# A change to a kernel

A Trainium2 kernel in raw Bass. Each change is traced through the code before it is run; then its result is given, and at the end why.

## The inputs

From the reference program:

~~~python
kernel_name = 'mk_hybrid_d1_jaxref_r4_1c4de5'
~~~

The reference program's inputs, by name, type and shape:

~~~text
L0_attn_a_x: float32 [1, 2048, 512]
L0_attn_a_w_project: float32 [1536, 512]
L0_attn_a_w_out: float32 [512, 512]
L0_attn_b_time_decay: float32 [512]
L0_attn_b_time_first: float32 [512]
L0_attn_b_time_mix_k: float32 [1, 1, 512]
L0_attn_b_time_mix_v: float32 [1, 1, 512]
L0_attn_b_time_mix_r: float32 [1, 1, 512]
L0_attn_b_key_w: float32 [512, 512]
L0_attn_b_value_w: float32 [512, 512]
L0_attn_b_receptance_w: float32 [512, 512]
L0_attn_b_output_w: float32 [512, 512]
L0_ffn_gate_w: float32 [512, 32]
L0_ffn_w_gate: float32 [32, 512, 352]
L0_ffn_w_up: float32 [32, 512, 352]
L0_ffn_w_down: float32 [32, 352, 512]
L0_ffn_sw_gate: float32 [512, 704]
L0_ffn_sw_up: float32 [512, 704]
L0_ffn_sw_down: float32 [704, 512]
~~~

## The kernel

This version passes the check below. Parts that the changes do not touch are left out, as marked.

~~~python
from contextlib import ExitStack
import numpy as np
import concourse.bass as bass
from concourse import mybir
F32 = mybir.dt.float32
F32R = mybir.dt.float32r
BF16 = mybir.dt.bfloat16
I32 = mybir.dt.int32
U32 = mybir.dt.uint32
ALU = mybir.AluOpType
ACT = mybir.ActivationFunctionType
AX = mybir.AxisListType
P = 128
T = 2048
D = 512
KD = D // P
NT = T // P
BT = 4
NB = NT // BT
BW = BT * P
NH = 16
HD = D // NH
EPS = 1e-5
MASKED = -1e30
LOWEST = -3e38
class Chain:
    def __init__(self, eng, sem):
        self.eng, self.sem, self.n = eng, sem, 0
    def step(self, instruction):
        instruction.then_inc(self.sem, 1)
        self.n += 1
    def wait(self):
        self.eng.wait_ge(self.sem, self.n)
    def link(self, instruction):
        self.step(instruction)
        self.wait()
# ... lines 37 to 39 left out
    def sem(self, name):
        self.sems.append(self.nc.alloc_semaphore(name=name))
        return self.sems[-1]
# ... lines 43 to 53 left out
        self.stats = scope.enter_context(nc.sbuf_tensor(f"{name}_stats", [P, n_blocks, BT, 6], F32))
        self.mean_var = scope.enter_context(nc.sbuf_tensor(f"{name}_mean_var", [P, n_blocks, BT, 2], F32))
        self.var = scope.enter_context(nc.sbuf_tensor(f"{name}_var", [P, n_blocks, BT], F32))
# ... lines 57 to 60 left out
        self.var_ready = k.sem(f"{name}_var_ready")
        self.std_ready = k.sem(f"{name}_std_ready")
    def vector_stats(self, chain, b, x):
        v = chain.eng
        for t in range(BT):
            chain.step(v.bn_stats(self.stats[:, b, t, :], x[:, t, :]))
        chain.wait()
        for t in range(BT):
            chain.step(v.bn_aggr(self.mean_var[:, b, t, :], self.stats[:, b, t, :]))
        chain.wait()
        v.tensor_scalar(self.var[:, b, :], self.mean_var[:, b, :, 1], EPS, None, ALU.add).then_inc(self.var_ready, 1)
    def scalar_root(self, act, b):
        act.wait_ge(self.var_ready, b + 1)
        act.activation(self.std[:, b, :], self.var[:, b, :], ACT.Sqrt).then_inc(self.std_ready, 1)
# ... lines 75 to 82 left out
    def vector_normalize(self, v, b, t, out, x):
        return v.tensor_scalar(out, x, self.mean_var[:, b, t, 0:1], self.rstd[:, b, t:t + 1],
                               ALU.subtract, ALU.mult)
# ... lines 86 to 93 left out
        def sb(name, shape, dt=F32):
            return s.enter_context(nc.sbuf_tensor(name, shape, dt))
# ... lines 96 to 104 left out
        norm = Norm(k, "a_norm", s)
        p_turn = s.enter_context(nc.psum_tensor("a_p_turn", [P, 2, BW], F32))
        p_mm = s.enter_context(nc.psum_tensor("a_p_mm", [P, 4, BW], F32))
        x_in_sem = [k.sem(f"a_x_loaded{b}") for b in range(NB)]
        w_loaded = k.sem("a_w_loaded")
        blank = k.sem("a_blank")
        ident_ready = k.sem("a_ident_ready")
        steps = k.sem("a_vector_steps")
        normed = k.sem("a_normed")
        turned = k.sem("a_turned")
        xT_hi_ready, xT_lo_ready = k.sem("a_xT_hi_ready"), k.sem("a_xT_lo_ready")
        w_hi_ready, w_lo_ready = k.sem("a_w_hi_ready"), k.sem("a_w_lo_ready")
        product = k.sem("a_product")
# ... lines 118 to 182 left out
                def normalize(b):
                    v.wait_ge(x_in_sem[b], 16)
                    norm.vector_stats(chain, b, x_in[:, b * BT:(b + 1) * BT, :])
                    norm.vector_rstd(chain, b)
                    for t in range(BT):
                        norm.vector_normalize(v, b, t, x_in[:, b * BT + t, :], x_in[:, b * BT + t, :]).then_inc(normed, 1)
# ... lines 189 to 216 left out
                def turn(b, c):
                    n = b * KD + c
                    if c == 0:
                        pe.wait_ge(normed, (b + 1) * BT)
                    if n >= 2:
                        pe.wait_ge(xT_lo_ready, n - 1)
                    for t in range(BT):
                        m = pe.transpose(p_turn[:, n % 2, t * P:(t + 1) * P], x_in[:, b * BT + t, c * P:(c + 1) * P], ident)
                    m.then_inc(turned, 1)
# ... lines 226 to 253 left out
def stage_attention(k, ident, values, qk_hi, qk_lo, shift_rows, heads_out):
# ... lines 255 to 261 left out
    steps = [(j, kt) for j in range(NB) for kt in range((j + 1) * BT)]
    row_steps = [(t, c) for j in range(NB) for t in range(j * BT, (j + 1) * BT) for c in range(j + 1)]
    last_step = [m for m, (j, kt) in enumerate(steps) if kt == (j + 1) * BT - 1]
    NSTEP = len(steps)
    assert len(row_steps) == NSTEP
    NPROB, NCOL, NROWB = 4, 2, 2
    LAG, LEAD = 2, 22
# ... lines 269 to 276 left out
    with ExitStack() as s:
        def sb(name, shape, dt=F32):
            return s.enter_context(nc.sbuf_tensor(name, shape, dt))
# ... lines 280 to 296 left out
        p_out = s.enter_context(nc.psum_tensor("b_p_out", [P, BW], F32))
        p_turn = s.enter_context(nc.psum_tensor("b_p_turn", [P, BW], F32))
# ... lines 299 to 334 left out
        with nc.Block() as block:
# ... lines 336 to 484 left out
            def _(pe):
# ... lines 486 to 540 left out
                def pair(n, i, next_loads):
# ... lines 542 to 548 left out
                    for m in range(NSTEP):
# ... lines 550 to 566 left out
                        if m in shift_at and not (shift_at[m][1] and is_last(n)):
                            j, ahead = shift_at[m]
# ... lines 569 to 580 left out
def stage_attn_out(k, x, wo, ident, heads, resid):
    nc = k.nc
    with ExitStack() as s:
        def sb(name, shape, dt=F32):
            return s.enter_context(nc.sbuf_tensor(name, shape, dt))
        w = sb("c_w", [P, KD, D])
        heads_t = sb("c_heads_t", [P, 2, KD, P])
        p_turn = s.enter_context(nc.psum_tensor("c_p_turn", [P, 2, KD, P], F32))
        p_mm = s.enter_context(nc.psum_tensor("c_p_mm", [P, 2, D], F32))
        x_loaded, w_loaded = k.sem("c_x_loaded"), k.sem("c_w_loaded")
        turned, turned_copied = k.sem("c_turned"), k.sem("c_turned_copied")
        product, added = k.sem("c_product"), k.sem("c_added")
        with nc.Block() as block:
# ... lines 594 to 611 left out
            def _(pe):
                def turn(t):
                    if t >= 2:
                        pe.wait_ge(turned_copied, t - 1)
                    for c in range(KD):
                        m = pe.transpose(p_turn[:, t % 2, c, :], heads[:, t, c * P:(c + 1) * P], ident)
                    m.then_inc(turned, 1)
# ... lines 619 to 653 left out
class Dispatch:
    def __init__(self, k, scope, name):
        def sb(what, shape, dt):
            return scope.enter_context(k.nc.sbuf_tensor(f"{name}_{what}", shape, dt))
# ... lines 658 to 665 left out
def stage_router(k, name, ident, resid, gate_w, shared_up, shared_down, xn_rows, acc_rows, disp):
# ... lines 667 to 671 left out
    with ExitStack() as s:
        def sb(what, shape, dt=F32):
            return s.enter_context(nc.sbuf_tensor(f"{name}_{what}", shape, dt))
        xn = sb("xn", [P, 2 * BT, D])
# ... lines 676 to 681 left out
        norm = Norm(k, f"{name}_norm", s)
# ... lines 683 to 688 left out
        top = sb("top", [P, NT, 8])
# ... lines 690 to 732 left out
        p_mm = s.enter_context(nc.psum_tensor(f"{name}_p_mm", [P, 4, BW], F32))
# ... lines 734 to 737 left out
        with ExitStack() as early:
            def sb_early(what, shape, dt=F32):
                return early.enter_context(nc.sbuf_tensor(f"{name}_{what}", shape, dt))
# ... lines 741 to 752 left out
        def sem(what):
            return k.sem(f"{name}_{what}")
# ... lines 755 to 757 left out
        consts, pool_steps, steps = sem("consts"), sem("pool_steps"), sem("vector_steps")
        normed, turned, xTf_ready, logits_done, logits_read = sem("normed"), sem("turned"), sem("xTf_ready"), sem("logits_done"), sem("logits_read")
        group_done, xT_hi_ready, xT_lo_ready = sem("group_done"), sem("xT_hi_ready"), sem("xT_lo_ready")
        top_ready, exp_ready = sem("top_ready"), sem("exp_ready")
# ... lines 762 to 779 left out
        with nc.Block() as block:
# ... lines 781 to 809 left out
            def _(pool):
# ... lines 811 to 832 left out
                def row_hots(i, g):
                    for n in range(*hots_at.get((i, g), (0, 0))):
                        kk, t = hots[n]
# ... lines 836 to 900 left out
            def _(v):
# ... lines 902 to 924 left out
                def tile_hots(i, g):
                    for n in range(*hots_at.get((i, g), (0, 0))):
                        kk, t = hots[n]
# ... lines 928 to 1029 left out
                def left_over(modulus):
                    scaled, shift = (171.0, 9) if modulus == 3 else (1.0, 1)
# ... lines 1032 to 1078 left out
            def _(pe):
# ... lines 1080 to 1104 left out
                def turn(i):
                    slot = ORDER[i] % 2
                    if ORDER[i] < 2:
                        pe.wait_ge(xn_reloaded[slot], 16)
                    for c in range(KD):
                        q = i * PER + c
                        wait_bank(q)
                        for t in range(BT):
                            m = pe.transpose(p_mm[:, q % 4, t * P:(t + 1) * P], xn[:, slot * BT + t, c * P:(c + 1) * P], ident)
                        m.then_inc(group_done, 1)
# ... lines 1115 to 1179 left out
def stage_experts(k, name, ident, weights, xn_rows, acc_rows, disp):
    nc = k.nc
    with ExitStack() as s:
        def sb(what, shape, dt=F32):
            return s.enter_context(nc.sbuf_tensor(f"{name}_{what}", shape, dt))
        NROWS, NY = 6, 3
# ... lines 1186 to 1197 left out
        p_turn = s.enter_context(nc.psum_tensor(f"{name}_p_turn", [P, KD, P], F32))
# ... lines 1199 to 1202 left out
        def sem(what):
            return k.sem(f"{name}_{what}")
        consts, loaded = sem("consts"), sem("loaded")
        gathered = [sem(f"gathered{i}") for i in range(NROWS)]
        turned, rows_hi_ready, rows_lo_ready = sem("turned"), sem("rows_hi_ready"), sem("rows_lo_ready")
# ... lines 1208 to 1210 left out
        tiles_done, y_ready, y_free, added = sem("tiles_done"), sem("y_ready"), sem("y_free"), sem("added")
# ... lines 1212 to 1222 left out
        with nc.Block() as block:
# ... lines 1224 to 1237 left out
            def _(pool):
# ... lines 1239 to 1258 left out
                with pool.Fori(0, MAX_TURNS) as r:
                    with pool.If(r < n_turns):
                        for q in range(PER_TURN):
                            t = in_turn(r, q)
                            pool.wait_ge(turned, t - 1)
                            pool.sem_inc(gather_order, 1)
                            gather(t + AHEAD, (2 + q + AHEAD) % NROWS)
                            add(t, (2 + q) % NROWS, (2 + q) % NY)
                for i in range(NROWS):
                    pool.wait_ge(gathered[i], (n_turns + 1) * 16)
                    pool.sem_inc(gather_order, 1)
                pool.wait_ge(added, (n_turns * PER_TURN + 2) * 16)
                pool.sem_inc(add_order, 1)
            @block.scalar
            def _(act):
                def copy_rows(t, i):
                    act.wait_ge(turned, t + 1)
                    act.activation(rows_hi[:, i, :, :], p_turn[:], ACT.Copy).then_inc(rows_hi_ready, 1)
# ... lines 1277 to 1279 left out
                def split_next(t):
# ... lines 1281 to 1284 left out
                    act.sem_inc(hi_free, 1)
                    act.wait_ge(split_done, FIRST_PIECES + t)
                    act.sem_inc(hi_free, 1)
                    if not isinstance(t, int):
                        act.wait_ge(tiles_done, t - 1)
                        act.sem_inc(hi_free, 1)
                    act.activation(hi[:, bass.ds(place, PIECE)], raw[:, bass.ds(source, PIECE)], ACT.Copy).then_inc(split_hi_ready, 1)
                def copy_hidden(t, i):
                    act.wait_ge(hidden_turned, t + 1)
                    act.activation(hidden_hi[:, i, :, :], p_hid[:], ACT.Copy).then_inc(hidden_hi_ready, 1)
                def scale_y(t, i, n):
                    act.wait_ge(tiles_done, t + 1)
                    act.wait_ge(y_free, t + 1)
                    act.activation(y[:, n, :], p_y[:, i, :], ACT.Copy, scale=disp.row_weights[:, bass.ds(t, 1)]).then_inc(y_ready, 1)
# ... lines 1299 to 1301 left out
                for piece in range(2):
                    act.activation(hi[:, piece * PIECE:(piece + 1) * PIECE], raw[:, piece * PIECE:(piece + 1) * PIECE], ACT.Copy).then_inc(split_hi_ready, 1)
                copy_rows(1, 1)
                act.wait_ge(loaded, 32)
                act.activation(hi[:, WORDS:WORDS + PIECE], raw[:, WORDS:WORDS + PIECE], ACT.Copy).then_inc(split_hi_ready, 1)
# ... lines 1307 to 1324 left out
            def _(v):
                def rest_of_rows(t, i):
                    v.wait_ge(rows_hi_ready, t + 1)
                    v.tensor_tensor(rows_lo[:, i, :, :], p_turn[:], rows_hi[:, i, :, :].bitcast(F32), ALU.subtract).then_inc(rows_lo_ready, 1)
                def multiply(t, i):
                    v.wait_ge(gate_ready, t + 1)
                    v.wait_ge(products_ready, 2 * t + 2)
                    v.tensor_tensor(hidden[:, i, 0:M], gate[:, i, :], p_up[:, i, 0:M], ALU.mult).then_inc(hidden_ready, 1)
                def rest_of_piece(t):
# ... lines 1334 to 1336 left out
                    v.tensor_tensor(lo[:, bass.ds(place, PIECE)], raw[:, bass.ds(source, PIECE)], hi[:, bass.ds(place, PIECE)].bitcast(F32),
                                    ALU.subtract).then_inc(split_done, 1)
                def rest_of_hidden(t, i):
                    v.wait_ge(hidden_hi_ready, t + 1)
                    v.tensor_tensor(hidden_lo[:, i, :, :], p_hid[:], hidden_hi[:, i, :, :].bitcast(F32), ALU.subtract).then_inc(hidden_lo_ready, 1)
                def next_ids(t, i):
                    v.wait_ge(added, (t - 1) * 16)
                    v.sem_inc(ids_free, 1)
# ... lines 1345 to 1350 left out
                for n, at in enumerate((0, PIECE)):
                    v.wait_ge(split_hi_ready, n + 1)
                    v.tensor_tensor(lo[:, at:at + PIECE], raw[:, at:at + PIECE], hi[:, at:at + PIECE].bitcast(F32), ALU.subtract).then_inc(split_done, 1)
                rest_of_rows(1, 1)
                v.wait_ge(split_hi_ready, FIRST_PIECES)
                v.tensor_tensor(lo[:, WORDS:WORDS + PIECE], raw[:, WORDS:WORDS + PIECE], hi[:, WORDS:WORDS + PIECE].bitcast(F32), ALU.subtract).then_inc(split_done, 1)
# ... lines 1357 to 1371 left out
            def _(pe):
                def turn_rows(n, i, count):
# ... lines 1374 to 1376 left out
                    m.then_inc(turned, 1)
# ... lines 1378 to 1386 left out
                def turn_hidden(t, i):
                    pe.wait_ge(hidden_ready, t + 1)
                    for c in range(MC):
                        m = pe.transpose(p_hid[:, c, :], hidden[:, i, c * P:(c + 1) * P], ident)
                    m.then_inc(hidden_turned, 1)
                def down(t, i, at):
                    pe.wait_ge(hidden_lo_ready, t + 1)
                    parts = [(c, x, w) for c in range(MC) for x, w in ((hidden_hi, hi), (hidden_hi, lo), (hidden_lo, hi))]
                    for n, (c, x, w) in enumerate(parts):
                        z = P if c < MC - 1 else MTAIL
                        m = pe.matmul(p_y[:, i, :], x[0:z, i, c, :], w[0:z, bass.ds(at + UP + c * D, D)],
# ... lines 1398 to 1413 left out
                turn_rows(3, 1, 1)
                with pe.Fori(0, MAX_TURNS) as r:
                    with pe.If(r < n_turns):
                        for q in range(PER_TURN):
                            t, i = in_turn(r, q), q % 2
                            up(t, i, where(t))
                            down(t - 1, 1 - i, where(t - 1))
                            turn_hidden(t, i)
                            pe.wait_ge(rows_lo_ready, t + 2)
                            turn_rows((4 + q) % NROWS, i, r + (4 + q) // NROWS + 1)
                down(n_turns * PER_TURN + 1, 1, where(n_turns * PER_TURN + 1))
NEG = -1e38
# ... lines 1426 to 1706 stand in the diff
    a = {n: np.asarray(inputs["L0_ffn_" + n]) for n in ("gate_w", "w_gate", "w_up", "w_down", "sw_gate", "sw_up", "sw_down")}
    pair = np.stack([a["w_gate"], a["w_up"]], 2)
    pair = pair.reshape(E, KD, P, 2 * M).transpose(0, 2, 1, 3)
    down = np.pad(a["w_down"], ((0, 0), (0, MC * P - M), (0, 0)))
    down = down.reshape(E, MC, P, D).transpose(0, 2, 1, 3).reshape(E, P, MC * D)
    whole = np.stack([a["sw_gate"][:, :FULL * P].reshape(D, FULL, P), a["sw_up"][:, :FULL * P].reshape(D, FULL, P)], 2)
    shared = np.concatenate([whole.reshape(D, 2 * FULL * P), a["sw_gate"][:, FULL * P:], a["sw_up"][:, FULL * P:]], 1)
    return {
        "gate_w": on_partitions(a["gate_w"]),
        "sup": on_partitions(shared),
        "sdown": np.ascontiguousarray(a["sw_down"]),
        "experts": np.ascontiguousarray(np.concatenate([pair.reshape(E, P, UP), down], 2)),
    }
def lay_rwkv(inputs):
# ... lines 1721 to 1723 left out
    return {
        "mixes": np.ascontiguousarray(np.stack([column(a["time_mix_" + n]) for n in "kvr"], 1)),
        "decay": np.ascontiguousarray(column(a["time_decay"])),
        "first": np.ascontiguousarray(column(a["time_first"])),
        "wkvr": np.ascontiguousarray(np.stack([on_partitions(a[n].T) for n in ("key_w", "value_w", "receptance_w")], 1)),
        "wout": on_partitions(a["output_w"].T),
    }
OPERANDS = ["x", "w_project", "w_attn_out", "gate_w", "shared_up", "shared_down", "expert_weights",
            "mixes", "decay", "first", "w_kvr", "w_rwkv_out"]
def build(nc, x, w_project, w_attn_out, gate_w, shared_up, shared_down, expert_weights,
          mixes, decay, first, w_kvr, w_rwkv_out, out):
    x2, out2 = x.rearrange("b t d -> (b t) d"), out.rearrange("b t d -> (b t) d")
    with ExitStack() as ctx:
        k = Kernel(nc)
        qk_hi, qk_lo = k.dram("qk_hi", [2 * D, T]), k.dram("qk_lo", [2 * D, T])
        shift_rows = k.dram("shift_rows", [2, 2 * BW])
        ident = ctx.enter_context(nc.sbuf_tensor("ident", [P, P], F32))[:]
        def layer(n, fill):
            xn_rows, acc_rows = k.dram(f"xn_rows{n}", [ROWS, D]), k.dram(f"acc_rows{n}", [ROWS, D])
            with ExitStack() as s:
                disp = Dispatch(k, s, f"disp{n}")
                with ExitStack() as r:
                    resid = r.enter_context(nc.sbuf_tensor(f"resid{n}", [P, NT, D], F32))
# ... lines 1747 to 1774 left out
        out_stored = k.sem("out_stored")
        with nc.Block() as block:
            @block.sync
            def _(sp):
                sp.dma_start(out2, second_rows).then_inc(out_stored, 16)
                sp.wait_ge(out_stored, 16)
# ... lines 1781 to 1803 left out
~~~

## The check

Each version is built for the chip and then run in the instruction-level simulator with its race detector on. The run must end, and the outputs must be finite and agree with the reference within bounds. A version can fail by a data race, a semaphore race, a deadlock, NaN or inf, wrong values, a read of memory that it has not written, or a refusal by the build. The simulator fills memory that was never written with NaN and refuses most reads of bytes that still belong to an earlier tile.

## Change 1, to the kernel above

~~~diff
--- before.py
+++ after.py
@@ -1426,281 +1426,334 @@
 def stage_rwkv(k, ident, x_rows, mixes, decay, first, w_kvr, w_out, out_rows):
     nc = k.nc
     K_, V_, R_ = range(3)
+    PP_, BB_, AA_ = range(3)
+    UNITS = NB * KD
+    NV, NY = 3, 4
     with ExitStack() as s:
         def sb(what, shape, dt=F32):
             return s.enter_context(nc.sbuf_tensor(f"r_{what}", shape, dt))
-        xn = sb("xn", [P, BT, D])
-        xT = sb("xT", [P, 2, KD, BW + 1])
-        NMIX = 3
-        mixed = sb("mixed", [P, NMIX, KD, BW])
+        xn = sb("xn", [P, 2, BT, D])
+        xT = sb("xT", [P, KD, BW + 1])
+        mixed = sb("mixed", [P, 2, 3, KD, BW])
+        shifted = sb("shifted", [P, KD, BW])
         wkvr = sb("wkvr", [P, 3, KD, D])
         wo = sb("wo", [P, KD, D])
         mix = sb("mix", [P, 3, KD])
         mix1 = sb("mix1", [P, 3, KD])
         w = sb("w", [P, KD])
+        w_neg = sb("w_neg", [P, KD])
         u = sb("u", [P, KD])
-        kvr = sb("kvr", [P, 3, 2, KD, BW])
-        pp = sb("pp", [P, KD, BW + 1])
-        aa = sb("aa", [P, KD, BW + 1])
-        bb = sb("bb", [P, KD, BW + 1])
-        keep = sb("keep", [P, KD, BW])
-        take = sb("take", [P, KD, BW])
-        ev = sb("ev", [P, KD, BW])
-        peak = sb("peak", [P, KD, BW])
-        e1 = sb("e1", [P, KD, BW])
-        e2 = sb("e2", [P, KD, BW])
-        x_add = sb("x_add", [P, 2, D])
+        u_neg = sb("u_neg", [P, KD])
+        kk = sb("k", [P, 2, BW])
+        vv = sb("v", [P, NV, BW])
+        er = sb("er", [P, NV, BW])
+        delta = sb("delta", [P, 2, BW])
+        kt = sb("kt", [P, 2, 2, BW])
+        e = sb("e", [P, NV, 2, BW])
+        ev = sb("ev", [P, 2, BW])
+        top = sb("top", [P, 2, BW])
+        below = sb("below", [P, BW])
+        y = sb("y", [P, NY, BW])
+        state = sb("state", [P, 3, KD, BW + 1])
+        x_add = sb("x_add", [P, BT, D])
         norm = Norm(k, "r_norm", s)
-        p_turn = s.enter_context(nc.psum_tensor("r_p_turn", [P, 2, BW], F32))
-        p_mm = s.enter_context(nc.psum_tensor("r_p_mm", [P, 4, BW], F32))
-        p_out = s.enter_context(nc.psum_tensor("r_p_out", [P, 2, D], F32))
+        p_turn = s.enter_context(nc.psum_tensor("r_p_turn", [P, BW], F32))
+        p_mm = s.enter_context(nc.psum_tensor("r_p_mm", [P, 3, BW], F32))
+        p_out = s.enter_context(nc.psum_tensor("r_p_out", [P, BT, D], F32))
         def sem(what):
             return k.sem(f"r_{what}")
-        x_loaded, vec_loaded, w_loaded, wo_loaded = sem("x_loaded"), sem("vec_loaded"), sem("w_loaded"), sem("wo_loaded")
-        steps, w_exp, normed, turned, xT_ready = sem("vector_steps"), sem("w_exp"), sem("normed"), sem("turned"), sem("xT_ready")
+        x_first = [sem(f"x_first{t}") for t in range(BT)]
+        x_loaded = [sem(f"x_loaded{i}") for i in range(2)]
+        w_loaded = [sem(f"w_loaded{j}") for j in range(3)]
+        vec_loaded, wo_loaded = sem("vec_loaded"), sem("wo_loaded")
+        steps, act_steps, pool_steps = sem("vector_steps"), sem("scalar_steps"), sem("pool_steps")
+        w_exp, vec_ready = sem("w_exp"), sem("vec_ready")
+        normed, turned, xT_ready = sem("normed"), sem("turned"), sem("xT_ready")
         scaled, mixed_ready, product, copied = sem("scaled"), sem("mixed_ready"), sem("product"), sem("copied")
-        pp_ready, keep_exponent, peak_ready = sem("pp_ready"), sem("keep_exponent"), sem("peak_ready")
-        take_exponent, e1_exponent, e2_exponent, ev_ready, weights_ready, e_ready = sem("take_exponent"), sem("e1_exponent"), sem("e2_exponent"), sem("ev_ready"), sem("weights_ready"), sem("e_ready")
-        scans_done, fraction_ready, y_ready, pool_steps = sem("scans_done"), sem("fraction_ready"), sem("y_ready"), sem("pool_steps")
-        out_ready, out_added = sem("out_ready"), sem("out_added")
-        x_add_loaded = [sem(f"x_add_loaded{i}") for i in range(2)]
-        out_stored = [sem(f"out_stored{i}") for i in range(2)]
+        delta_ready, kt_ready, e_ready, ev_ready = sem("delta_ready"), sem("kt_ready"), sem("e_ready"), sem("ev_ready")
+        scans_done, top_ready, y_ready, y_used, out_ready, out_added = sem("scans_done"), sem("top_ready"), sem("y_ready"), sem("y_used"), sem("out_ready"), sem("out_added")
+        x_add_loaded = [sem(f"x_add_loaded{t}") for t in range(BT)]
+        out_stored = [sem(f"out_stored{t}") for t in range(BT)]
         x_tiles, out_tiles = rows(x_rows), rows(out_rows)
-        NPROD = 3 * KD
         with nc.Block() as block:
             @block.sync
             def _(sp):
-                def load_x(b):
-                    sp.dma_start(xn[:], x_tiles[:, b * BT:(b + 1) * BT, :]).then_inc(x_loaded, 16)
-                load_x(0)
+                for t in range(BT):
+                    sp.dma_start(xn[:, 0, t, :], x_tiles[:, t, :]).then_inc(x_first[t], 16)
                 sp.dma_start(mix[:], mixes).then_inc(vec_loaded, 16)
                 sp.dma_start(w[:], decay).then_inc(vec_loaded, 16)
                 sp.dma_start(u[:], first).then_inc(vec_loaded, 16)
-                sp.dma_start(wkvr[:], w_kvr).then_inc(w_loaded, 16)
+                for j in range(3):
+                    sp.dma_start(wkvr[:, j, :, :], w_kvr[:, j, :, :]).then_inc(w_loaded[j], 16)
+                sp.dma_start(xn[:, 1, :, :], x_tiles[:, BT:2 * BT, :]).then_inc(x_loaded[1], 16)
                 sp.dma_start(wo[:], w_out).then_inc(wo_loaded, 16)
-                for b in range(1, NB):
-                    sp.wait_ge(turned, b * KD)
-                    load_x(b)
-                for t in range(NT):
-                    if t >= 2:
-                        sp.wait_ge(out_stored[t % 2], 16 * (t // 2))
-                    sp.dma_start(x_add[:, t % 2, :], x_tiles[:, t, :]).then_inc(x_add_loaded[t % 2], 16)
-                    sp.wait_ge(out_added, t + 1)
-                    sp.dma_start(out_tiles[:, t, :], x_add[:, t % 2, :]).then_inc(out_stored[t % 2], 16)
-                for i in range(2):
-                    sp.wait_ge(out_stored[i], 16 * NT // 2)
+                for t in range(BT):
+                    sp.dma_start(x_add[:, t, :], x_tiles[:, t, :]).then_inc(x_add_loaded[t], 16)
+                for b in range(2, NB):
+                    sp.wait_ge(turned, (b - 1) * BT)
+                    sp.dma_start(xn[:, b % 2, :, :], x_tiles[:, b * BT:(b + 1) * BT, :]).then_inc(x_loaded[b % 2], 16)
+                for b in range(NB):
+                    for t in range(BT):
+                        sp.wait_ge(out_added, b * BT + t + 1)
+                        sp.dma_start(out_tiles[:, b * BT + t, :], x_add[:, t, :]).then_inc(out_stored[t], 16)
+                    for t in range(BT):
+                        sp.wait_ge(out_stored[t], 16 * (b + 1))
+                        if b + 1 < NB:
+                            sp.dma_start(x_add[:, t, :], x_tiles[:, (b + 1) * BT + t, :]).then_inc(x_add_loaded[t], 16)
             @block.gpsimd
             def _(pool):
                 chain = Chain(pool, pool_steps)
-                for b in range(NB):
-                    kb, vb = kvr[:, K_, b % 2], kvr[:, V_, b % 2]
-                    pool.wait_ge(pp_ready, (b + 1) * KD)
-                    pool.tensor_tensor(take[:], kb, pp[:, :, 1:BW + 1], ALU.subtract).then_inc(take_exponent, 1)
-                    pool.wait_ge(peak_ready, (b + 1) * KD)
-                    if b >= 1:
-                        pool.wait_ge(y_ready, b)
-                    pool.tensor_tensor(e2[:], kb, peak[:], ALU.subtract).then_inc(e2_exponent, 1)
-                    pool.wait_ge(weights_ready, 2 * (b + 1))
-                    pool.wait_ge(copied, b * NPROD + 2 * KD)
-                    pool.tensor_tensor(ev[:], take[:], vb, ALU.mult).then_inc(ev_ready, 1)
-                    pool.wait_ge(scans_done, (b + 1) * 2 * KD)
-                    pool.wait_ge(e_ready, (b + 1) * (KD + 1))
-                    chain.step(pool.tensor_tensor(keep[:], e1[:], aa[:, :, 0:BW], ALU.mult))
-                    chain.step(pool.tensor_tensor(ev[:], e2[:], vb, ALU.mult))
+                def fraction_top(n):
+                    c = n % KD
+                    pool.wait_ge(e_ready, n + 1)
+                    chain.step(pool.tensor_tensor(vv[:, n % NV, :], e[:, n % NV, 1, :], vv[:, n % NV, :], ALU.mult))
+                    pool.wait_ge(scans_done, 2 * (n + 1))
+                    if n >= 2:
+                        pool.wait_ge(y_ready, n - 1)
+                    chain.step(pool.tensor_tensor(top[:, n % 2, :], e[:, n % NV, 0, :], state[:, AA_, c, 0:BW], ALU.mult))
                     chain.wait()
-                    pool.tensor_tensor(keep[:], keep[:], ev[:], ALU.add).then_inc(fraction_ready, 1)
+                    pool.tensor_tensor(top[:, n % 2, :], top[:, n % 2, :], vv[:, n % NV, :], ALU.add).then_inc(top_ready, 1)
+                for n in range(UNITS):
+                    if n >= 1:
+                        fraction_top(n - 1)
+                    pool.wait_ge(kt_ready, n + 1)
+                    pool.wait_ge(copied, 3 * n + V_ + 1)
+                    if n >= 2:
+                        pool.wait_ge(scans_done, 2 * (n - 1))
+                    chain.link(pool.tensor_tensor(ev[:, n % 2, :], kt[:, n % 2, 1, :], vv[:, n % NV, :], ALU.mult))
+                    pool.sem_inc(ev_ready, 1)
+                fraction_top(UNITS - 1)
             @block.scalar
             def _(act):
-                def scale_mixes(b, j):
-                    n = b * 3 + j
-                    act.wait_ge(xT_ready, (b + 1) * (KD + 1))
-                    if n >= NMIX:
-                        act.wait_ge(product, (n - NMIX + 1) * KD)
+                chain = Chain(act, act_steps)
+                def copy_rows(b, t):
+                    if t == 0 and b >= 1:
+                        act.wait_ge(scaled, 3 * KD + (b - 1) * 6 * KD)
+                        act.wait_ge(mixed_ready, 3)
+                        chain.link(act.activation(xT[:, :, 0:1], xT[:, :, BW:BW + 1], ACT.Copy))
+                    act.wait_ge(turned, b * BT + t + 1)
+                    src = p_out[:, t, :] if b == 0 else p_turn[:]
+                    act.activation(xT[:, :, 1 + t * P:1 + (t + 1) * P], src.rearrange("p (c t) -> p c t", c=KD), ACT.Copy).then_inc(xT_ready, 1)
+                def scale_rows(b, j):
+                    act.wait_ge(xT_ready, (b + 1) * BT)
+                    if b >= 2:
+                        act.wait_ge(product, (b - 1) * KD * 3)
                     for c in range(KD):
-                        act.activation(mixed[:, n % NMIX, c, :], xT[:, b % 2, c, 1:BW + 1], ACT.Copy,
-                                       scale=mix[:, j, c:c + 1]).then_inc(scaled, 1)
-                def copy_products(b, j):
+                        act.activation(mixed[:, b % 2, j, c, :], xT[:, c, 1:BW + 1], ACT.Copy, scale=mix[:, j, c:c + 1]).then_inc(scaled, 1)
+                def scale_shifted(b, j):
+                    if b * 3 + j > 3:
+                        act.wait_ge(mixed_ready, b * 3 + j)
                     for c in range(KD):
-                        n = b * NPROD + j * KD + c
-                        act.wait_ge(product, n + 1)
-                        if b >= 2 and c == 0:
-                            act.wait_ge(*((e2_exponent, b - 1), (fraction_ready, b - 1), (out_ready, (b - 1) * BT))[j])
-                        act.activation(kvr[:, j, b % 2, c, :], p_mm[:, n % 4, :], ACT.Exp if j == R_ else ACT.Copy,
-                                       scale=-1.0 if j == R_ else 1.0).then_inc(copied, 1)
-                def weights(b):
-                    act.wait_ge(keep_exponent, (b + 1) * KD)
-                    act.activation(keep[:], keep[:], ACT.Exp).then_inc(weights_ready, 1)
-                    act.wait_ge(take_exponent, b + 1)
-                    act.activation(take[:], take[:], ACT.Exp).then_inc(weights_ready, 1)
-                def e_weights(b):
-                    act.wait_ge(e1_exponent, b + 1)
-                    act.activation(e1[:], e1[:], ACT.Exp).then_inc(e_ready, 1)
-                    act.wait_ge(e2_exponent, b + 1)
-                    for c in range(KD):
-                        act.activation(e2[:, c, :], e2[:, c, :], ACT.Exp, bias=u[:, c:c + 1]).then_inc(e_ready, 1)
+                        act.activation(shifted[:, c, :], xT[:, c, 0:BW], ACT.Copy, scale=mix1[:, j, c:c + 1]).then_inc(scaled, 1)
+                def copy_product(n, j):
+                    act.wait_ge(product, 3 * n + j + 1)
+                    if j == K_:
+                        if n >= 2:
+                            act.wait_ge(delta_ready, n - 1)
+                        act.activation(kk[:, n % 2, :], p_mm[:, j, :], ACT.Copy).then_inc(copied, 1)
+                    elif j == V_:
+                        if n >= NV:
+                            act.wait_ge(top_ready, n - NV + 1)
+                        act.activation(vv[:, n % NV, :], p_mm[:, j, :], ACT.Copy).then_inc(copied, 1)
+                    else:
+                        if n >= NV:
+                            act.wait_ge(y_ready, n - NV + 1)
+                        act.activation(er[:, n % NV, :], p_mm[:, j, :], ACT.Exp, scale=-1.0).then_inc(copied, 1)
+                def keep_take(n):
+                    c = n % KD
+                    act.wait_ge(delta_ready, n + 1)
+                    if n >= 2:
+                        act.wait_ge(scans_done, 2 * (n - 1))
+                    chain.step(act.activation(kt[:, n % 2, 0, :], delta[:, n % 2, :], ACT.Relu, bias=w_neg[:, c:c + 1]))
+                    chain.link(act.activation(kt[:, n % 2, 1, :], delta[:, n % 2, :], ACT.Relu, bias=w[:, c:c + 1], scale=-1.0))
+                    act.activation(kt[:, n % 2, :, :], kt[:, n % 2, :, :], ACT.Exp, scale=-1.0).then_inc(kt_ready, 1)
+                def past_now(n):
+                    c = n % KD
+                    if n >= NV:
+                        act.wait_ge(y_ready, n - NV + 1)
+                    chain.step(act.activation(e[:, n % NV, 0, :], delta[:, n % 2, :], ACT.Relu, bias=u[:, c:c + 1]))
+                    chain.link(act.activation(e[:, n % NV, 1, :], delta[:, n % 2, :], ACT.Relu, bias=u_neg[:, c:c + 1], scale=-1.0))
+                    act.activation(e[:, n % NV, :, :], e[:, n % NV, :, :], ACT.Exp, scale=-1.0).then_inc(e_ready, 1)
                 norm.scalar_root(act, 0)
                 act.wait_ge(vec_loaded, 48)
-                act.activation(w[:], w[:], ACT.Exp).then_inc(w_exp, 1)
-                scale_mixes(0, K_)
-                scale_mixes(0, V_)
-                for b in range(NB + 1):
-                    if b < NB:
-                        scale_mixes(b, R_)
-                    if b + 1 < NB:
-                        norm.scalar_root(act, b + 1)
-                    if b < NB:
-                        copy_products(b, K_)
-                    if b >= 1:
-                        weights(b - 1)
-                    if b < NB:
-                        copy_products(b, V_)
-                        if b + 1 < NB:
-                            scale_mixes(b + 1, K_)
-                    if b >= 1:
-                        e_weights(b - 1)
-                    if b < NB:
-                        copy_products(b, R_)
-                        if b + 1 < NB:
-                            scale_mixes(b + 1, V_)
+                act.activation(w_neg[:], w[:], ACT.Exp).then_inc(w_exp, 1)
+                for t in range(BT):
+                    copy_rows(0, t)
+                for j in range(3):
+                    scale_rows(0, j)
+                norm.scalar_root(act, 1)
+                act.wait_ge(vec_ready, 3)
+                for n in range(UNITS):
+                    b, c = n // KD, n % KD
+                    ahead = b + 1 < NB
+                    copy_product(n, K_)
+                    if ahead and c < 2:
+                        copy_rows(b + 1, 2 * c)
+                    if ahead and c >= 2:
+                        scale_rows(b + 1, c - 1)
+                    keep_take(n)
+                    copy_product(n, V_)
+                    if ahead and c < 2:
+                        copy_rows(b + 1, 2 * c + 1)
+                    if ahead and c == 1:
+                        scale_rows(b + 1, 0)
+                    if ahead and c >= 1:
+                        scale_shifted(b + 1, c - 1)
+                    past_now(n)
+                    copy_product(n, R_)
+                    if b + 2 < NB and c == 2:
+                        norm.scalar_root(act, b + 2)
             @block.vector
             def _(v):
                 chain = Chain(v, steps)
-                def front(b):
-                    v.wait_ge(x_loaded, 16 * (b + 1))
-                    norm.vector_stats(chain, b, xn[:])
+                def normalize(b):
                     norm.vector_rstd(chain, b)
                     for t in range(BT):
-                        norm.vector_normalize(v, b, t, xn[:, t, :], xn[:, t, :]).then_inc(normed, 1)
+                        norm.vector_normalize(v, b, t, xn[:, b % 2, t, :], xn[:, b % 2, t, :]).then_inc(normed, 1)
+                def stats(b):
+                    v.wait_ge(x_loaded[b % 2], 16 * (b // 2 + b % 2))
+                    norm.vector_stats(chain, b, xn[:, b % 2, :, :])
+                def finish_mix(b, j):
                     if b == 0:
-                        v.memset(xT[:, 0, :, 0:1], 0.0).then_inc(xT_ready, 1)
+                        for c in range(KD):
+                            v.wait_ge(scaled, j * KD + c + 1)
+                            chain.step(v.scalar_tensor_tensor(mixed[:, 0, j, c, :], xT[:, c, 0:BW], mix1[:, j, c:c + 1], mixed[:, 0, j, c, :], ALU.mult, ALU.add))
+                        chain.wait()
+                        v.sem_inc(mixed_ready, 1)
                     else:
-                        v.tensor_copy(xT[:, b % 2, :, 0:1], xT[:, (b - 1) % 2, :, BW:BW + 1]).then_inc(xT_ready, 1)
-                    for c in range(KD):
-                        n = b * KD + c
-                        v.wait_ge(turned, n + 1)
-                        v.tensor_copy(xT[:, b % 2, c, 1:BW + 1], p_turn[:, n % 2, :]).then_inc(xT_ready, 1)
-                def finish_mix(b, j):
-                    n = b * 3 + j
-                    for c in range(KD):
-                        v.wait_ge(scaled, n * KD + c + 1)
-                        v.scalar_tensor_tensor(mixed[:, n % NMIX, c, :], xT[:, b % 2, c, 0:BW], mix1[:, j, c:c + 1],
-                                               mixed[:, n % NMIX, c, :], ALU.mult, ALU.add).then_inc(mixed_ready, 1)
-                def recurrence_1(b):
-                    kb = kvr[:, K_, b % 2]
-                    if b == 0:
-                        chain.step(v.memset(pp[:, :, 0:1], NEG))
-                        chain.step(v.memset(aa[:, :, 0:1], 0.0))
-                        chain.step(v.memset(bb[:, :, 0:1], 0.0))
-                    else:
-                        v.wait_ge(fraction_ready, b)
-                        for carry in (pp, aa, bb):
-                            chain.step(v.tensor_copy(carry[:, :, 0:1], carry[:, :, BW:BW + 1]))
-                    chain.wait()
-                    v.wait_ge(copied, b * NPROD + KD)
-                    for c in range(KD):
-                        v.tensor_tensor_scan(pp[:, c, 1:BW + 1], w[:, c:c + 1].to_broadcast([P, BW]), kb[:, c, :], pp[:, c, 0:1],
-                                             ALU.add, ALU.max).then_inc(pp_ready, 1)
-                    v.wait_ge(pp_ready, (b + 1) * KD)
-                    if b >= 1:
-                        v.wait_ge(y_ready, b)
-                    for c in range(KD):
-                        v.scalar_tensor_tensor(peak[:, c, :], kb[:, c, :], u[:, c:c + 1], pp[:, c, 0:BW], ALU.add, ALU.max).then_inc(peak_ready, 1)
-                    for c in range(KD):
-                        v.scalar_tensor_tensor(keep[:, c, :], pp[:, c, 0:BW], w[:, c:c + 1], pp[:, c, 1:BW + 1], ALU.add, ALU.subtract).then_inc(keep_exponent, 1)
-                    v.wait_ge(peak_ready, (b + 1) * KD)
-                    v.tensor_tensor(e1[:], pp[:, :, 0:BW], peak[:], ALU.subtract).then_inc(e1_exponent, 1)
-                def recurrence_2(b):
-                    v.wait_ge(weights_ready, 2 * (b + 1))
-                    for c in range(KD):
-                        v.tensor_tensor_scan(bb[:, c, 1:BW + 1], keep[:, c, :], take[:, c, :], bb[:, c, 0:1], ALU.mult, ALU.add).then_inc(scans_done, 1)
-                    v.wait_ge(ev_ready, b + 1)
-                    for c in range(KD):
-                        v.tensor_tensor_scan(aa[:, c, 1:BW + 1], keep[:, c, :], ev[:, c, :], aa[:, c, 0:1], ALU.mult, ALU.add).then_inc(scans_done, 1)
-                def recurrence_3(b):
-                    v.wait_ge(scans_done, (2 * b + 1) * KD)
-                    v.wait_ge(e_ready, (b + 1) * (KD + 1))
-                    v.wait_ge(e2_exponent, b + 1)
-                    chain.link(v.tensor_tensor(peak[:], e1[:], bb[:, :, 0:BW], ALU.mult))
-                    chain.link(v.tensor_tensor(peak[:], peak[:], e2[:], ALU.add))
-                    v.wait_ge(copied, (b + 1) * NPROD)
-                    chain.link(v.scalar_tensor_tensor(peak[:], kvr[:, R_, b % 2], 1.0, peak[:], ALU.add, ALU.mult))
-                    chain.link(v.reciprocal(peak[:], peak[:]))
-                    v.wait_ge(fraction_ready, b + 1)
-                    v.tensor_tensor(kvr[:, R_, b % 2], keep[:], peak[:], ALU.mult).then_inc(y_ready, 1)
+                        v.wait_ge(scaled, 3 * KD + ((b - 1) * 3 + j + 1) * 2 * KD)
+                        v.tensor_tensor(mixed[:, b % 2, j, :, :], mixed[:, b % 2, j, :, :], shifted[:], ALU.add).then_inc(mixed_ready, 1)
+                def advance_peak(n):
+                    c = n % KD
+                    v.wait_ge(copied, 3 * n + K_ + 1)
+                    chain.link(v.tensor_tensor_scan(state[:, PP_, c, 1:BW + 1], w[:, c:c + 1].to_broadcast([P, BW]), kk[:, n % 2, :], state[:, PP_, c, 0:1], ALU.add, ALU.max))
+                    if n >= 2:
+                        v.wait_ge(e_ready, n - 1)
+                    v.tensor_tensor(delta[:, n % 2, :], kk[:, n % 2, :], state[:, PP_, c, 0:BW], ALU.subtract).then_inc(delta_ready, 1)
+                def sums(n):
+                    c = n % KD
+                    v.wait_ge(kt_ready, n + 1)
+                    v.tensor_tensor_scan(state[:, BB_, c, 1:BW + 1], kt[:, n % 2, 0, :], kt[:, n % 2, 1, :], state[:, BB_, c, 0:1], ALU.mult, ALU.add).then_inc(scans_done, 1)
+                    v.wait_ge(ev_ready, n + 1)
+                    v.tensor_tensor_scan(state[:, AA_, c, 1:BW + 1], kt[:, n % 2, 0, :], ev[:, n % 2, :], state[:, AA_, c, 0:1], ALU.mult, ALU.add).then_inc(scans_done, 1)
+                def fraction(n):
+                    c = n % KD
+                    v.wait_ge(scans_done, 2 * n + 1)
+                    v.wait_ge(e_ready, n + 1)
+                    chain.link(v.tensor_tensor(below[:], e[:, n % NV, 0, :], state[:, BB_, c, 0:BW], ALU.mult))
+                    chain.link(v.tensor_tensor(below[:], below[:], e[:, n % NV, 1, :], ALU.add))
+                    v.wait_ge(copied, 3 * n + R_ + 1)
+                    chain.link(v.scalar_tensor_tensor(below[:], er[:, n % NV, :], 1.0, below[:], ALU.add, ALU.mult))
+                    chain.link(v.reciprocal(below[:], below[:]))
+                    v.wait_ge(top_ready, n + 1)
+                    if n >= NY:
+                        v.wait_ge(y_used, n - NY + 1)
+                    v.tensor_tensor(y[:, n % NY, :], top[:, n % 2, :], below[:], ALU.mult).then_inc(y_ready, 1)
+                    v.wait_ge(y_ready, n + 1)
+                    if n + KD < UNITS:
+                        v.wait_ge(scans_done, 2 * n + 2)
+                        v.wait_ge(delta_ready, n + 1)
+                        chain.link(v.tensor_copy(state[:, :, c, 0:1], state[:, :, c, BW:BW + 1]))
                 def add_out(b):
-                    for t in range(b * BT, (b + 1) * BT):
-                        v.wait_ge(out_ready, t + 1)
-                        v.wait_ge(x_add_loaded[t % 2], 16 * (t // 2 + 1))
-                        v.tensor_tensor(x_add[:, t % 2, :], p_out[:, t % 2, :], x_add[:, t % 2, :], ALU.add).then_inc(out_added, 1)
-                front(0)
+                    for t in range(BT):
+                        if t < BT - 1:
+                            v.wait_ge(out_ready, b * (BT - 1) + t + 1)
+                        else:
+                            v.wait_ge(y_used, (b + 1) * KD)
+                        v.wait_ge(x_add_loaded[t], 16 * (b + 1))
+                        v.tensor_tensor(x_add[:, t, :], p_out[:, t, :], x_add[:, t, :], ALU.add).then_inc(out_added, 1)
+                chain.step(v.memset(xT[:, :, 0:1], 0.0))
+                chain.step(v.memset(state[:, PP_, :, 0:1], NEG))
+                chain.link(v.memset(state[:, BB_:AA_ + 1, :, 0:1], 0.0))
+                for t in range(BT):
+                    v.wait_ge(x_first[t], 16)
+                    chain.step(v.bn_stats(norm.stats[:, 0, t, :], xn[:, 0, t, :]))
+                chain.wait()
+                for t in range(BT):
+                    chain.step(v.bn_aggr(norm.mean_var[:, 0, t, :], norm.stats[:, 0, t, :]))
+                chain.wait()
+                v.tensor_scalar(norm.var[:, 0, :], norm.mean_var[:, 0, :, 1], EPS, None, ALU.add).then_inc(norm.var_ready, 1)
+                normalize(0)
                 v.wait_ge(w_exp, 1)
-                chain.step(v.tensor_scalar(w[:], w[:], -1.0, None, ALU.mult))
-                chain.step(v.tensor_scalar(mix1[:], mix[:], -1.0, 1.0, ALU.mult, ALU.add))
-                chain.wait()
+                v.wait_ge(vec_loaded, 48)
+                v.tensor_scalar(mix1[:], mix[:], -1.0, 1.0, ALU.mult, ALU.add).then_inc(vec_ready, 1)
+                v.tensor_scalar(w[:], w_neg[:], -1.0, None, ALU.mult).then_inc(vec_ready, 1)
+                v.tensor_scalar(u_neg[:], u[:], -1.0, None, ALU.mult).then_inc(vec_ready, 1)
+                v.wait_ge(vec_ready, 3)
+                v.wait_ge(xT_ready, BT)
                 finish_mix(0, K_)
+                stats(1)
                 finish_mix(0, V_)
-                for b in range(NB + 1):
-                    if b < NB:
-                        finish_mix(b, R_)
-                    if b + 1 < NB:
-                        front(b + 1)
-                    if b >= 2:
-                        recurrence_3(b - 2)
-                    if b >= 1:
-                        recurrence_1(b - 1)
-                    if b + 1 < NB:
-                        finish_mix(b + 1, K_)
-                    if b >= 1:
-                        recurrence_2(b - 1)
-                    if b >= 2:
-                        add_out(b - 2)
-                    if b + 1 < NB:
-                        finish_mix(b + 1, V_)
-                recurrence_3(NB - 1)
+                finish_mix(0, R_)
+                normalize(1)
+                for n in range(UNITS + 2):
+                    b, c = n // KD, n % KD
+                    if 1 <= n <= UNITS:
+                        sums(n - 1)
+                    if n < UNITS:
+                        advance_peak(n)
+                    if n >= 2:
+                        fraction(n - 2)
+                    if n < UNITS:
+                        if b + 1 < NB and c >= 1:
+                            finish_mix(b + 1, c - 1)
+                        if b + 2 < NB and c == 1:
+                            stats(b + 2)
+                        if b + 2 < NB and c == 3:
+                            normalize(b + 2)
+                    if c == 2 and 1 <= b < NB:
+                        add_out(b - 1)
                 add_out(NB - 1)
             @block.tensor
             def _(pe):
-                def turn(b):
-                    pe.wait_ge(normed, (b + 1) * BT)
+                def turn(b, t):
+                    pe.wait_ge(normed, b * BT + t + 1)
+                    if b * BT + t > BT:
+                        pe.wait_ge(xT_ready, b * BT + t)
+                    dst = p_out[:, t, :] if b == 0 else p_turn[:]
                     for c in range(KD):
-                        n = b * KD + c
-                        if n >= 2:
-                            pe.wait_ge(xT_ready, (n - 2) + (n - 2) // KD + 2)
-                        for t in range(BT):
-                            m = pe.transpose(p_turn[:, n % 2, t * P:(t + 1) * P], xn[:, t, c * P:(c + 1) * P], ident)
-                        m.then_inc(turned, 1)
-                def project(b, j):
-                    pe.wait_ge(mixed_ready, (b * 3 + j + 1) * KD)
-                    for c in range(KD):
-                        n = b * NPROD + j * KD + c
-                        if n >= 4:
-                            pe.wait_ge(copied, n - 3)
-                        for kc in range(KD):
-                            m = pe.matmul(p_mm[:, n % 4, :], wkvr[:, j, kc, c * P:(c + 1) * P], mixed[:, (b * 3 + j) % NMIX, kc, :],
-                                          start=(kc == 0), stop=(kc == KD - 1))
-                        m.then_inc(product, 1)
-                def output(b):
-                    pe.wait_ge(y_ready, b + 1)
-                    for i in range(BT):
-                        t = b * BT + i
-                        if t >= 2:
-                            pe.wait_ge(out_added, t - 1)
-                        for c in range(KD):
-                            m = pe.matmul(p_out[:, t % 2, :], kvr[:, R_, b % 2, c, i * P:(i + 1) * P], wo[:, c, :], start=(c == 0), stop=(c == KD - 1))
-                        m.then_inc(out_ready, 1)
-                turn(0)
-                pe.wait_ge(w_loaded, 16)
-                pe.wait_ge(wo_loaded, 16)
-                for b in range(NB):
-                    project(b, K_)
-                    if b + 1 < NB:
-                        turn(b + 1)
-                    project(b, V_)
-                    if b >= 2:
-                        output(b - 2)
-                    project(b, R_)
-                output(NB - 2)
-                output(NB - 1)
+                        m = pe.transpose(dst[:, c * P:(c + 1) * P], xn[:, b % 2, t, c * P:(c + 1) * P], ident)
+                    m.then_inc(turned, 1)
+                def project(n, j):
+                    b, c = n // KD, n % KD
+                    if b == 0 and c == 0:
+                        pe.wait_ge(w_loaded[j], 16)
+                    if c == 0:
+                        pe.wait_ge(mixed_ready, b * 3 + j + 1)
+                    if n >= 1:
+                        pe.wait_ge(copied, 3 * (n - 1) + j + 1)
+                    for kc in range(KD):
+                        m = pe.matmul(p_mm[:, j, :], wkvr[:, j, kc, c * P:(c + 1) * P], mixed[:, b % 2, j, kc, :], start=(kc == 0), stop=(kc == KD - 1))
+                    m.then_inc(product, 1)
+                def output(n):
+                    b, c = n // KD, n % KD
+                    if n == 0:
+                        pe.wait_ge(wo_loaded, 16)
+                        pe.wait_ge(xT_ready, BT)
+                    pe.wait_ge(y_ready, n + 1)
+                    for t in range(BT):
+                        if c == 0 and b >= 1:
+                            pe.wait_ge(out_added, (b - 1) * BT + t + 1)
+                        m = pe.matmul(p_out[:, t, :], y[:, n % NY, t * P:(t + 1) * P], wo[:, c, :], start=(c == 0), stop=(c == KD - 1))
+                        if t == BT - 1:
+                            m.then_inc(y_used, 1)
+                        elif c == KD - 1:
+                            m.then_inc(out_ready, 1)
+                for t in range(BT):
+                    turn(0, t)
+                for n in range(UNITS):
+                    b, c = n // KD, n % KD
+                    if n >= 3:
+                        output(n - 3)
+                    project(n, K_)
+                    if b + 1 < NB and c < 2:
+                        turn(b + 1, 2 * c)
+                    project(n, V_)
+                    if b + 1 < NB and c < 2:
+                        turn(b + 1, 2 * c + 1)
+                    project(n, R_)
+                for n in range(UNITS - 3, UNITS):
+                    output(n)
 def on_partitions(w):
     return np.ascontiguousarray(w.reshape(-1, P, w.shape[-1]).transpose(1, 0, 2))
 def lay_ffn(inputs):
~~~

### Trace

1. The hunk rewrites `stage_rwkv`, in order:
- Buffers: `xn` 2 slots, `xT` one slot, `mixed` 2x3, new `shifted`, `w_neg`, `u_neg`. Per-unit rings are `kk`/`delta`/`kt`/`ev`/`top` (2), `vv`/`er`/`e` (3) and `y` (4), plus one `state` for PP/BB/AA and `x_add` with 4 slots.
- PSUM: `p_turn` 1 bank, `p_mm` 3, `p_out` 4.
- Semaphores: per-tile `x_first`, per-slot `x_loaded`, `w_loaded[j]`, `vec_ready`, `y_used` and others.
- sp: split loads, reloads, stores.
- pool: `fraction_top` and `ev`.
- act: row copies, scaling, Relu/Exp weights.
- vector: mixing, scans, fraction, carry, `add_out`.
- PE: `turn`, `project`, `output` by unit, 16 units.

2. Space. New SBUF per partition in KiB: xn 16, xT 8, mixed 48, shifted 8, wkvr 24, wo 8, kk 4, vv 6, er 6, delta 4, kt 8, e 12, ev 4, top 4, below 2, y 8, state 24, x_add 8, about 202. The removed set was about 204 (kvr 48, six work buffers 48, and so on). No growth. PSUM is 1+3+4 = 8 banks, exactly full.

3. Loads. `stats(b)` waits for `16 * (b // 2 + b % 2)`: b=1 gives 16 on slot 1, b=2 gives 16 on slot 0 (b=0 used `x_first`), b=3 gives 32 on slot 1. Increments match. The slot 0 reload waits `turned` 4 and slot 1 waits 8, so PE has read all old tiles. `vec_loaded` is awaited only at 48, the full total of three DMAs. Each `w_loaded[j]` has one DMA. `x_add[t]` is reloaded only after `out_stored[t]` reaches `16*(b+1)`.

4. Constants. act writes `w_neg = Exp(w)`; vector waits `w_exp` and overwrites `w` with the negative. `mix1`, `w`, `u_neg` give `vec_ready` 3, awaited by vector and by act before its unit loop. act's own later read of `w_neg` is ordered through w_exp and vec_ready. `mix` and `u` are covered by the 48.

5. Does the new arithmetic agree? With d = k - p and w negative: keep = exp(p+w-max(p+w,k)) = exp(-relu(d-w)), bias `w_neg`. Take = exp(-relu(w-d)), bias `w`, scale -1. Past = exp(-relu(d+u)); now = exp(-relu(-d-u)), bias `u_neg`. All four match. The first token has p = -1e38, so d = 1e38, finite; keep and past become 0, take and now 1; the denominator is 1. No inf arises.

6. `xT`, single slot. `copy_rows(1,0)` waits `scaled` 12 and `mixed_ready` 3: act's reads and vector's `finish_mix(0,*)` reads are done. For b=2 it waits 12+24 = 36, all row and shifted scalings of block 1. Vector reads xT only in block 0, so the constant 3 suffices. Column BW was written by act itself; `scale_rows(b-1)` waited `xT_ready` for all rows. The `link` finishes the carry before column BW is rewritten. Column 0 of block 0 comes from the linked memset.

7. `scaled` order for later blocks: c=1 issues rows 0 then shifted 0; c=2 rows 1, shifted 1; c=3 rows 2, shifted 2. Each pair is 8, so `3*KD + ((b-1)*3+j+1)*2*KD` is exact: b=1,j=0 is 20. `shifted` is reused only after `mixed_ready >= b*3+j`: b=1,j=1 waits 4, the finish of (1,0). `mixed[b%2]` for b=2 waits product 12, all of block 0. The `sem_inc(mixed_ready)` calls follow `chain.wait()`, so they stand for completed work and precede the later engine increments.

8. Turning. Block 0 uses four `p_out` banks; `output(0)` waits `xT_ready` 4, so act has read them. `turn(1,0)` is the first use of `p_turn`. `turn(1,1)` waits 5, `turn(1,2)` 6, `turn(2,0)` 8: each is the preceding copy. Act's reads and PE's writes of one bank are thus never concurrent, the collision the Trainium skill's PSUM page warns of.

9. Input rings. `kk` at n=2 waits `delta_ready` 1: delta(0) followed a linked scan. `vv` at n=3 waits `top_ready` 1; that final pool add follows its chained operations and the linked `ev(0)`. `er` and `e` at n=3 wait `y_ready` 1; y(0) follows vector's linked reads and `top_ready`, hence pool's reads as well. `kt` at n=2 waits `scans_done` 2, both scans of unit 0; pool's read precedes through `ev_ready`.

10. `delta` at n=2 waits `e_ready` 1; the Exp follows the linked Relus reading delta(0), and keep_take's Relus were linked earlier. `ev` at n=2 waits `scans_done` 2. `top` at n=2 waits `y_ready` 1. `y` at n=4 waits `y_used` 1, on output(0)'s last matmul; the tensor engine page states that matmuls complete in program order.

11. Same-engine reads after writes: the DRAIN does not protect them, per the VectorE page. PP scan to delta is a `link`; BB scan to `below` waits `scans_done` 2n+1; each step on `below` is linked; Relu to Exp on act is linked; pool's final add follows `chain.wait()`.

12. Carry. Is column 0 overwritten while still needed? `fraction(0)` runs at vector trip 2; unit 4 first reads that column at trip 4. Before the copy, `delta_ready` 1 closes the PP read, the linked `below` the BB read, `top_ready` 1 pool's AA read, and `scans_done` 2 both scans. The copy is linked. Unit 12's carry is skipped since 12+4 is not below 16.

13. `p_mm[:, j]` in project(n,j) waits `copied` 3(n-1)+j+1, matching act's K,V,R order. `p_out` holds four open groups, each in its own bank, started at c=0. output(4) waits `out_added` t+1 per bank. add_out(0) waits `out_ready` 1..3 and `y_used` 4, set by output(3). The last add_out waits out_ready 10..12 and y_used 16.

14. Could the trips deadlock? Vector trip n needs kt and ev of n-1, K product copy n, e(n-2), top(n-2), and y_used n-5. Pool trip n-1 supplies ev(n-1), needing kt(n-1) and scans of n-2. fraction_top(n-2) sits in the same pool trip. Act trip n needs delta(n), before vector's fraction, and y_ready n-2 from vector trip n-1. PE trip n starts with output(n-3), needing y_ready n-2, also vector trip n-1. No cycle there.

15. Block edge: PE trip 7 runs output(4), needing add_out(0) at the end of vector trip 6; that needs output(3), PE trip 6, whose y came in vector trip 5. `turn(1,1)` inside PE trip 0 needs copy_rows(1,0), which act runs after the K product. Act c=2 waits for `mixed_ready` 4 from vector trip 1. scalar_root(2) at act trip 2 follows stats(2) at vector trip 1. sp's waits on turned 4 and 8 need no store. Vector trips 16 and 17 finish sums(15), fraction(14), fraction(15); PE's tail gives outputs 13 to 15.

16. Operands: scans keep the old form; Relu bias is [P,1]; pool touches SBUF only; vector takes at most one PSUM input; copies are at most 4-D; PE output stays in one bank. `Norm`'s rstd lines are left out; the stage uses them as other stages do, so the verdict does not rest on them.

17. No fault is found. The riskiest access is the carry copy over `state[:, :, c, 0:1]`, closed by `v.wait_ge(top_ready, n + 1)` with `v.wait_ge(delta_ready, n + 1)` and the final `chain.link`. The forecast is a pass; residual risk lies in one missed order among many rings.

Verdict before the run: it passes the check (chance of passing: 84 in 100).

### Result

The version passed the check. It also gave the right result on a Trainium2 chip.

## Why change 1 passed

A near version failed with a data race:

~~~text
RaceCondition: Single-core race (core 0)
WRITE(r_xT) without proper synchronization with prior op READ(r_xT) which is DVE instruction #2130, but this WRITE is only synchronized with DVE instructions through #2129.
[cut]
~~~

From that version to this one:

~~~diff
--- before.py
+++ after.py
@@ -1490,8 +1490,8 @@
                 for t in range(BT):
                     sp.dma_start(x_add[:, t, :], x_tiles[:, t, :]).then_inc(x_add_loaded[t], 16)
+                for b in range(2, NB):
+                    sp.wait_ge(turned, (b - 1) * BT)
+                    sp.dma_start(xn[:, b % 2, :, :], x_tiles[:, b * BT:(b + 1) * BT, :]).then_inc(x_loaded[b % 2], 16)
                 for b in range(NB):
-                    if 2 <= b + 2 < NB:
-                        sp.wait_ge(turned, (b + 1) * BT)
-                        sp.dma_start(xn[:, b % 2, :, :], x_tiles[:, (b + 2) * BT:(b + 3) * BT, :]).then_inc(x_loaded[b % 2], 16)
                     for t in range(BT):
                         sp.wait_ge(out_added, b * BT + t + 1)
@@ -1529,4 +1529,6 @@
                 def copy_rows(b, t):
                     if t == 0 and b >= 1:
+                        act.wait_ge(scaled, 3 * KD + (b - 1) * 6 * KD)
+                        act.wait_ge(mixed_ready, 3)
                         chain.link(act.activation(xT[:, :, 0:1], xT[:, :, BW:BW + 1], ACT.Copy))
                     act.wait_ge(turned, b * BT + t + 1)
~~~

The place most easily broken is the single-slot `xT`. Block 0's vector mixing reads `xT[:, c, 0:BW]`, while act rewrites column 0 and then the rows for block 1. Two added lines guard this in `copy_rows`. `act.wait_ge(mixed_ready, 3)` is the one that orders vector: each block 0 `sem_inc(mixed_ready, 1)` follows `chain.wait()`, so 3 means that all twelve reads have completed. The `scaled` wait is 12 and covers act's own scalings. For later blocks vector adds `shifted` and no longer reads `xT`, so the constant 3 is enough.

The near version lacked both waits. Act then reached the copy after K's product 1, which needs only `mixed_ready` 1, and after `norm.scalar_root(act, 1)`, which waits for the result of `stats(1)`. Vector's V and R mixing could still be running. The message says the `r_xT` write was synchronized with DVE only through #2129, while #2130 reads it. Likely the write is the column 0 copy and #2130 the first V mixing read after `stats(1)`; the message does not name the source lines. The deciding rule comes from the message and the code: a write needs a wait covering every earlier read on another engine. The Trainium skill likewise says that engines synchronize only through semaphores.

The trace in hindsight. Step 6 decided it: it found `mixed_ready` 3 before `copy_rows(1,0)` and saw that vector reads `xT` only in block 0. Recounted: `scaled` 12, 36 and 20, product 12, the SBUF sum of about 202 KiB and the eight PSUM banks all stand. Step 17 named the `state` carry as riskiest; the near version's run points to `xT`, which step 6 had closed. Step 16 left the unprinted rstd lines open; the simulator and chip passes settle those for these runs. The doubt about a missed order in the rings is settled for the simulator by its race detector, and the chip gave the right result.

To carry over. When a double-buffered tile becomes a single slot, list every engine that still reads the old block and find, before the first rewrite (a one-column carry included), a wait that covers the last read of each.
